# Attention result path: PE transposes in place of the selection matmul, with setup and dispatch work on GpSimd reordered

A Trainium2 kernel in raw Bass, reviewed for correctness before it was run.

## The reference

~~~python
import numpy as np
import jax
import jax.numpy as jnp
def _softmax(x, axis=-1):
    return jax.nn.softmax(x, axis=axis)
def _gelu(x):
    return jax.nn.gelu(x, approximate=True)
def _silu(x):
    return jax.nn.silu(x)
def _sigmoid(x):
    return jax.nn.sigmoid(x)
def _layernorm(x, axis=-1, eps=1e-05):
    m = jnp.mean(x, axis=axis, keepdims=True)
    v = jnp.var(x, axis=axis, keepdims=True)
    return (x - m) / jnp.sqrt(v + eps)
def _scatter_add(tgt, idx, src, axis=0):
    return tgt.at[idx].add(src)
def _segment_sum(src, seg, n):
    return jax.ops.segment_sum(src, seg, n)
kernel_name = 'mk_seq_preln_d1_jaxref_r8_b6a4eb'
def setup_inputs(seed: int=0):
    np.random.seed(seed)
    _w = jnp.asarray
    def _L0_attn_setup():
        import jax, jax.numpy as jnp
        import numpy as np
        K_HEADS = 16
        key = jax.random.key(seed)
        k1, k2 = jax.random.split(key)
        z = jax.random.normal(k1, (2, 256, 128), dtype=jnp.float32)
        W_qkv = jax.random.normal(k2, (384, 128), dtype=jnp.float32) * (1.0 / np.sqrt(128))
        return {'z': z, 'W_qkv': W_qkv}
    _L0_attn_in = _L0_attn_setup()
    def _L0_ffn_setup():
        import jax, jax.numpy as jnp
        import numpy as np
        TOP_K = 2
        CAPACITY = 512
        EPS = 1e-06
        W_SCALE = 0.02
        def _rms(x, w):
            return x * jax.lax.rsqrt(jnp.mean(x * x, axis=-1, keepdims=True) + EPS) * w
        key = jax.random.key(seed)
        ks = jax.random.split(key, 8)
        B, S, H, F, E = (8, 512, 128, 256, 8)
        F4 = F // 4
        return {'hidden_states': jax.random.normal(ks[0], (B, S, H), jnp.float32), 'Wr': jax.random.normal(ks[1], (H, E), jnp.float32) * W_SCALE, 'norm_w': jnp.ones((E, H), jnp.float32), 'Wg': jax.random.normal(ks[2], (E, H, F), jnp.float32) * W_SCALE, 'Wu': jax.random.normal(ks[3], (E, H, F), jnp.float32) * W_SCALE, 'Wd': jax.random.normal(ks[4], (E, F, H), jnp.float32) * W_SCALE, 'f_norm': jnp.ones((H,), jnp.float32), 'fWg': jax.random.normal(ks[5], (H, F4), jnp.float32) * W_SCALE, 'fWu': jax.random.normal(ks[6], (H, F4), jnp.float32) * W_SCALE, 'fWd': jax.random.normal(ks[7], (F4, H), jnp.float32) * W_SCALE}
    _L0_ffn_in = _L0_ffn_setup()
    _d = {'L0_attn_z': _L0_attn_in['z'], 'L0_attn_W_qkv': _L0_attn_in['W_qkv'], 'L0_ffn_Wr': _L0_ffn_in['Wr'], 'L0_ffn_norm_w': _L0_ffn_in['norm_w'], 'L0_ffn_Wg': _L0_ffn_in['Wg'], 'L0_ffn_Wu': _L0_ffn_in['Wu'], 'L0_ffn_Wd': _L0_ffn_in['Wd'], 'L0_ffn_f_norm': _L0_ffn_in['f_norm'], 'L0_ffn_fWg': _L0_ffn_in['fWg'], 'L0_ffn_fWu': _L0_ffn_in['fWu'], 'L0_ffn_fWd': _L0_ffn_in['fWd']}
    _x0 = _d['L0_attn_z']
    _d['L0_attn_z'] = jax.random.normal(jax.random.fold_in(jax.random.key(seed), 1), (4, 1024, 128), dtype=_x0.dtype)
    del _x0
    return _d
def reference(L0_attn_z, L0_attn_W_qkv, L0_ffn_Wr, L0_ffn_norm_w, L0_ffn_Wg, L0_ffn_Wu, L0_ffn_Wd, L0_ffn_f_norm, L0_ffn_fWg, L0_ffn_fWu, L0_ffn_fWd):
    def _L0_attn_ref(z, W_qkv):
        import jax, jax.numpy as jnp
        import numpy as np
        K_HEADS = 16
        b, n, D = z.shape
        k = K_HEADS
        Dh = D // k
        qkv = jnp.einsum('bnd,ed->bne', z, W_qkv)
        qkv = qkv.reshape(b, n, k, 3, Dh).transpose(3, 0, 2, 1, 4)
        q, kk, v = (qkv[0], qkv[1], qkv[2])
        scale = 1.0 / jnp.sqrt(jnp.asarray(Dh, dtype=z.dtype))
        scores = jnp.einsum('bhnd,bhmd->bhnm', q, kk) * scale
        A = jax.nn.softmax(scores, axis=-1)
        out = jnp.einsum('bhnm,bhmd->bhnd', A, v)
        return out.transpose(0, 2, 1, 3).reshape(b, n, D)
    def _L0_ffn_ref(hidden_states, Wr, norm_w, Wg, Wu, Wd, f_norm, fWg, fWu, fWd):
        import jax, jax.numpy as jnp
        import numpy as np
        TOP_K = 2
        CAPACITY = 512
        EPS = 1e-06
        W_SCALE = 0.02
        def _rms(x, w):
            return x * jax.lax.rsqrt(jnp.mean(x * x, axis=-1, keepdims=True) + EPS) * w
        B, S, H = hidden_states.shape
        E = Wr.shape[1]
        N = B * S
        x = hidden_states.reshape(N, H)
        probs = jax.nn.softmax(x @ Wr, axis=-1)
        w_topk, e_topk = jax.lax.top_k(probs, TOP_K)
        e_flat = e_topk.reshape(-1)
        oh = jax.nn.one_hot(e_flat, E, dtype=jnp.int32)
        pos = jnp.take_along_axis(jnp.cumsum(oh, axis=0) - 1, e_flat[:, None], axis=1)[:, 0]
        keep = pos < CAPACITY
        x_rep = jnp.repeat(x, TOP_K, axis=0)
        buf = jnp.zeros((E, CAPACITY, H), x.dtype).at[e_flat, pos].set(x_rep, mode='drop')
        h = _rms(buf, norm_w[:, None, :])
        gate = jax.nn.gelu(jnp.einsum('ech,ehf->ecf', h, Wg), approximate=False)
        up = jnp.einsum('ech,ehf->ecf', h, Wu)
        buf_out = jnp.einsum('ecf,efh->ech', gate * up, Wd) + buf
        exp_out = buf_out[e_flat, jnp.minimum(pos, CAPACITY - 1)]
        contrib = w_topk.reshape(-1)[:, None] * exp_out * keep[:, None].astype(x.dtype)
        combined = x + contrib.reshape(N, TOP_K, H).sum(axis=1)
        overflow = (~keep).reshape(N, TOP_K).any(axis=1)
        fh = _rms(x, f_norm)
        fout = jax.nn.gelu(fh @ fWg, approximate=False) * (fh @ fWu) @ fWd + x
        out = jnp.where(overflow[:, None], fout, combined)
        return out.reshape(B, S, H)
    x = L0_attn_z
    x = x + _L0_attn_ref(_layernorm(x, axis=-1), L0_attn_W_qkv)
    x = x + _L0_ffn_ref(_layernorm(x, axis=-1), L0_ffn_Wr, L0_ffn_norm_w, L0_ffn_Wg, L0_ffn_Wu, L0_ffn_Wd, L0_ffn_f_norm, L0_ffn_fWg, L0_ffn_fWu, L0_ffn_fWd)
    return x
_drawn_inputs = setup_inputs
def setup_inputs(seed=0):
    import zlib
    import numpy as np
    out = dict(_drawn_inputs(seed))
    spreads = {'L0_ffn_norm_w': (1.0, 0.6), 'L0_ffn_f_norm': (1.0, 0.6)}
    factors = {'L0_ffn_Wr': 2.97,
     'L0_ffn_Wg': 8.0,
     'L0_ffn_Wu': 8.0,
     'L0_ffn_Wd': 8.0,
     'L0_ffn_fWg': 8.0,
     'L0_ffn_fWu': 8.0,
     'L0_ffn_fWd': 8.0}
    for name, (base, spread) in spreads.items():
        noise = np.random.default_rng([zlib.crc32(name.encode()), seed]).standard_normal(out[name].shape)
        drawn = base * np.exp(spread * noise) if base else spread * noise
        out[name] = jnp.asarray(drawn.astype(out[name].dtype))
    for name, factor in factors.items():
        out[name] = (out[name] * factor).astype(out[name].dtype)
    return out
~~~

## The kernel before

This version passed the check below.

Parts that the change does not touch are left out, as marked.

~~~python
from contextlib import ExitStack
import concourse.bass as bass
from concourse import mybir
F32 = mybir.dt.float32
BF16 = mybir.dt.bfloat16
U32 = mybir.dt.uint32
ALU = mybir.AluOpType
ACT = mybir.ActivationFunctionType
AX = mybir.AxisListType
P = 128
B, S, D = 4, 1024, 128
N = B * S
H, DH = 16, 8
NPAIR = B * H // 2
TB = S // P
NT = N // P
HALF = 512
NPART = 3
PROD = NPART * NPART * DH
SHIFT = 96
KROWS = SHIFT + NPART
QBUF = 4
PRING = 4
E = 8
CAP = 512
assert E * CAP == NPAIR * P and N == NPAIR * P
CT = CAP // P
F = 256
FT = F // P
F4 = 64
ROW = D + 2
RW = E + 2 * F4
LN_EPS = 1e-5
RMS_EPS = 1e-6
SOFTMAX_SCALE = float(DH) ** -0.5
FAR = 1 << 16
# ... lines 37 to 39 left out
class Chain:
# ... lines 41 to 48 left out
    def __call__(self, ins):
        self.k += 1
        ins.then_inc(self.sem, 1)
        if self.it is None:
            self.eng.wait_ge(self.sem, self.base + self.k)
        else:
            self.eng.wait_ge(self.sem, self.it * self.per + (self.base + self.k))
def run_steps(eng, step, start, first, last, stop, unroll):
    for s in range(start, first):
        step(s, s % unroll, s // unroll)
# ... lines 59 to 69 left out
def attention_moe(nc, z, W_qkv, Wr, norm_w, Wg, Wu, Wd, f_norm, fWg, fWu, fWd, out, debug=None):
    with ExitStack() as ctx:
        def sb(name, shape, dt):
            return ctx.enter_context(nc.sbuf_tensor(name, shape, dt))
        q_parts = nc.dram_tensor("q_parts", (NPART, NPAIR * 2 * DH, S), BF16, kind="Internal").ap()
        k_parts = nc.dram_tensor("k_parts", (NPART, NPAIR * 2 * DH, S), BF16, kind="Internal").ap()
        slots_in = nc.dram_tensor("slots_in", (E * CAP, ROW), F32, kind="Internal").ap()
        tok_out = nc.dram_tensor("tok_out", (N * 2, D), F32, kind="Internal").ap()
# ... lines 78 to 86 left out
        loads = [ctx.enter_context(nc.semaphore(f"loads{u}")) for u in range(QBUF)]
# ... lines 88 to 92 left out
def load_pair(eng, pair, u, qo, ko, q_parts, k_parts, loads):
    for hd in range(2):
        rows = bass.ds(pair * (2 * DH) + hd * DH, DH)
        for i in range(NPART):
            r = i * NPART * DH
            eng.dma_start(qo[u][r:r + NPART * DH, hd, :],
                          q_parts[i:i + 1, rows, :].broadcast_to((NPART, DH, S))).then_inc(loads[u], 16)
            eng.dma_start(ko[u][r:r + NPART * DH, hd, :], k_parts[:, rows, :]).then_inc(loads[u], 16)
def phase_qkv(nc, z, W_qkv, q_parts, k_parts, x, v_all, qo, ko, loads, ident, identb):
    GT = 4
    G = NT // GT
    GC = GT * P
    assert GC == HALF
    with ExitStack() as ctx:
        def sb(name, shape, dt):
            return ctx.enter_context(nc.sbuf_tensor(name, shape, dt))
        def ps(name, shape, dt):
            return ctx.enter_context(nc.psum_tensor(name, shape, dt))
        def sem(name):
            return ctx.enter_context(nc.semaphore(name))
# ... lines 113 to 175 left out
        def _(pool):
            pool.memset(ident[:, :], 0.0).then_inc(masks, 1)
            pool.memset(identb[:, :], 0.0).then_inc(masks, 1)
            pool.wait_ge(masks, 2)
            for m in (ident, identb):
                pool.affine_select(out=m[:, :], in_=m[:, :], compare_op=ALU.not_equal, fill=1.0, base=0,
                                   pattern=[[-1, P]], channel_multiplier=1).then_inc(masks, 1)
            pool.memset(power[:, :], -0.5).then_inc(masks, 1)
            pool.wait_ge(masks, 5)
            def step(s, w, rnd):
# ... lines 186 to 194 left out
                if isinstance(s, int) and s == QBUF - 1:
                    pool.memset(v_all[:, :, :, :, DH:DH + 1], 1.0).then_inc(ones_set, 1)
                    pool.wait_ge(ones_set, 3 * QBUF + 1)
            steps(pool, step)
        @block.scalar
        def _(act):
            def step(s, w, rnd):
                v = 1 - w
                if has(s, -2):
                    for qk in range(2):
                        act.wait_ge(qk_ps, s * 2 + (qk - 3))
                        if not isinstance(s, int) or s >= 4:
                            act.wait_ge(parts_out[w], rnd * (2 * NPART * 16) - (2 * NPART * 16))
                        act.activation(part[:, w, qk, 0, :], ps_qk[:, w, qk, :], ACT.Copy).then_inc(hi_ready, 1)
                    act.wait_ge(v_ps, s - 1)
                    for t in range(GT):
# ... lines 211 to 213 left out
                if has(s, -1):
                    act.wait_ge(zT_ps, s)
                    act.activation(zT[:, v, :], ps_T[:, v, :], ACT.Copy).then_inc(zT_ready, 1)
                if has(s, -2):
                    for qk in range(2):
                        act.wait_ge(rest_ready, s * 2 + (qk - 3))
                        act.activation(part[:, w, qk, 1, :], rest[:, qk, :], ACT.Copy).then_inc(mid_ready, 1)
            steps(act, step)
        @block.vector
# ... lines 223 to 267 left out
        def _(pe):
# ... lines 269 to 274 left out
            def step(s, w, rnd):
                v = 1 - w
                if has(s, -2):
# ... lines 278 to 281 left out
                    for qk in range(2):
                        pe.matmul(ps_qk[:, w, qk, :], wT[:, qk, :, :].rearrange("p h d -> p (h d)"),
                                  zT[:, w, :], start=True, stop=True).then_inc(qk_ps, 1)
                    for t in range(GT):
                        ins = pe.matmul(ps_v[:, w, t, :, :, :].rearrange("p m h d -> p (m h d)"), zT[:, w, t * P:(t + 1) * P],
# ... lines 287 to 296 left out
def phase_attention(nc, q_parts, k_parts, Wr, norm_w, f_norm, fWg, fWu, fWd, slots_in, tok_out, v_all, qo, ko, loads,
                    x, gu_all, overflow, norms, ident, identb):
    with ExitStack() as ctx:
        def sb(name, shape, dt):
            return ctx.enter_context(nc.sbuf_tensor(name, shape, dt))
        def ps(name, shape, dt):
            return ctx.enter_context(nc.psum_tensor(name, shape, dt))
        def sem(name):
            return ctx.enter_context(nc.semaphore(name))
        EROWS = 4
        SFILLS = E * CAP // (P * EROWS)
        att = sb("att", [P, NPAIR, 2, TB, DH], F32)
        empty = sb("empty", [P, EROWS, ROW], F32)
        zeros = sb("zeros", [P, 2 * D], F32)
        vb = sb("vb", [P, 2, TB, 2, DH + 1], F32)
        prob = sb("prob", [P, PRING, 4, HALF], F32)
        avs = sb("avs", [P, HALF], F32)
        nmax = sb("nmax", [P, 2, 2 * TB], F32)
        nrest = sb("nrest", [P, 2, 2 * TB], F32)
        nparts = sb("nparts", [P, 2, NPART, TB], BF16)
        shift_rows = sb("shift_rows", [2 * NPART * TB, P], BF16)
        rden = sb("rden", [P, TB, 2], F32)
        pick = sb("pick", [P, 4, DH + 1], F32)
        norm_rows = sb("norm_rows", [E + 1, D], F32)
        fw_rows = sb("fw_rows", [P, 2 * F4], F32)
        rw = sb("rw", [P, RW], F32)
        before = sb("before", [P, P], BF16)
        ones = sb("ones", [P, P], BF16)
        iota_e = sb("iota_e", [P, E], F32)
        place = sb("place", [P, NT, 2], F32)
        carry = sb("carry", [P, E], F32)
        power = sb("power2", [P, TB], F32)
        sends = [sb(f"send{w}", [P, TB, 2, ROW], F32) for w in range(2)]
        x2T = sb("x2T", [P, S], F32)
        junk = sb("junk", [P, TB, D], F32)
# ... lines 332 to 356 left out
        TG = 4
        NG = NT // TG
        fwd = sb("fwd", [F4, D], F32)
        sh_gelu = sb("sh_gelu", [P, TG, F4], F32)
        sh_gu = sb("sh_gu", [P, TG, F4], F32)
        sh_guT = sb("sh_guT", [F4, 2, TG * P], F32)
        sh_x = sb("sh_x", [P, TG, D], F32)
        room = sb("room", [P, TG], F32)
        ps_s = ps("ps_s", [P, 2, S], F32)
        ps_t = ps("ps_t", [P, 2, HALF], F32)
        ps_av = ps("ps_av", [P, HALF], F32)
        ps_m = ps("ps_m", [P, HALF], F32)
        M_NM = ps_m[0:2 * NPART * TB, 0:P // 2].bitcast(BF16)
        M_AV = ps_m[:, 128:128 + 4 * 4 * (DH + 1)].rearrange("p (c j i) -> p c j i", c=4, j=4)
        filled = sem("filled")
        fills_out = sem("fills_out")
        slots_filled = sem("slots_filled")
        shifts_in = [sem(f"shifts_in{u}") for u in range(QBUF)]
        pick_set = sem("pick_set")
        scores_ready = sem("scores_ready")
        scores_reduced = sem("scores_reduced")
        keyed_ready = sem("keyed_ready")
        prob_ready = sem("prob_ready")
        av_done = sem("av_done")
        av_copied = sem("av_copied")
        v_ready = sem("v_ready")
        nparts_ready = sem("nparts_ready")
        misc_ready = sem("misc_ready")
        result_taken = sem("result_taken")
        rows_copied = sem("rows_copied")
        pool_own = sem("pool_own")
        passed = sem("passed")
        rden_ready = sem("rden_ready")
        av_cleared = sem("av_cleared")
        w_in = sem("w_in2")
        pool_set = sem("pool_set")
        norms_ps = sem("norms_ps")
        norms_ready = sem("norms_ready")
# ... lines 395 to 434 left out
        SIDE = 6
        ROUTED = {3: (0, 3), 4: (3, 6), 5: (6, TB)}
# ... lines 437 to 453 left out
        def _(sp):
            def load(pair, u):
                load_pair(sp, pair, u, qo, ko, q_parts, k_parts, loads)
            def step(s, u, rnd, what):
# ... lines 458 to 475 left out
                if has(s, 0):
                    sp.dma_start(tok_out[bass.ds(s * (2 * P), 2 * P), :].rearrange("(p r) d -> p (r d)", p=P),
                                 zeros[:, :]).then_inc(fills_out, 16)
                if has(s, 1):
# ... lines 480 to 482 left out
                        sp.dma_start(qo[w][SHIFT:SHIFT + NPART, hd, :],
                                     shift_rows[hd * NPART * TB:(hd + 1) * NPART * TB, :]).then_inc(shifts_in[w], 16)
            steps(sp, step, lambda b, r, part: None)
            sp.wait_ge(fills_out, NPAIR * 16)
        @block.gpsimd
        def _(pool):
            pool.memset(zeros[:, :], 0.0).then_inc(filled, 1)
            pool.memset(empty[:, :, 0:D], 0.0)
            pool.memset(empty[:, :, D:ROW], float(FAR)).then_inc(filled, 1)
            pool.memset(pick[:, :, :], 0.0).then_inc(pick_set, 1)
            pool.wait_ge(pick_set, 1)
            pool.affine_select(out=pick[:, :, :], in_=pick[:, :, :], compare_op=ALU.not_equal, fill=1.0, base=0,
                               pattern=[[-32, 4], [-1, DH + 1]], channel_multiplier=1).then_inc(pick_set, 1)
            pool.memset(power[:, :], -0.5).then_inc(pool_set, 1)
            pool.memset(ones[:, :], 1.0).then_inc(pool_set, 1)
            pool.iota(iota_e[:, :], pattern=[[1, E]], base=0, channel_multiplier=0,
                      allow_small_or_imprecise_dtypes=True).then_inc(pool_set, 1)
            pool.iota(place[:, :, :], pattern=[[2 * P, NT], [1, 2]], base=0, channel_multiplier=2,
                      allow_small_or_imprecise_dtypes=True).then_inc(pool_set, 1)
            pool.wait_ge(pool_set, 4)
            pool.affine_select(out=before[:, :], in_=ones[:, :], compare_op=ALU.is_gt, fill=0.0, base=0,
                               pattern=[[1, P]], channel_multiplier=-1).then_inc(pool_set, 1)
            own = Chain(pool, pool_own)
            att_rows = att[:, :, :, :, :].rearrange("p m h t d -> p t (m h) d")
            x_rows = x[:, :, :].rearrange("p t (m d) -> p t m d", d=DH)
            def send_rows(b, tiles):
                w = which(b)[0]
                for t in tiles:
                    for k in range(2):
                        pool.indirect_dma_start(
                            slots_in, bass.IndirectOffsetOnAxis(ap=send_to[w][:, t, k:k + 1], axis=0),
                            sends[w][:, t, k, :], None, bounds_check=E * CAP - 1, oob_is_err=False).then_inc(sent, 16)
            def route(b, r, part=0):
                if part > 0:
                    return
                last = which(b)[0] == 1
                if r == 0:
                    if last:
                        wait_apart(pool, send_ready, b + 1, passed2)
                        send_rows(b - 1, range(0, 4))
                    wait_apart(pool, result_taken, b * TB + (TB + 1), passed2)
                    xb = x_rows[:, bass.ds(b * TB, TB), :, :]
                    pool.tensor_tensor(xb, xb, att_rows[:, :, bass.ds(b * H, H), :], ALU.add).then_inc(result_added, 1)
                    if not last:
                        pool.wait_ge(send_set, 1)
                        pool.wait_ge(slots_filled, SFILLS * 16)
                        wait_apart(pool, send_ready, b + 1, passed2)
                        send_rows(b - 1, range(TB))
                if r == 1:
                    pool.wait_ge(veps_ready, b + 1)
                    pool.tensor_tensor(rstd[:, :], veps[:, :], power[:, :], ALU.pow).then_inc(rstd_ready, 1)
                    if last:
                        send_rows(b - 1, range(4, 6))
                if r == 3:
                    pool.wait_ge(meps_ready, b + 1)
                    pool.tensor_tensor(rs[:, :], meps[:, :], power[:, :], ALU.pow).then_inc(rs_ready, 1)
                    xf = x[:, bass.ds(b * TB, TB), :]
                    pool.tensor_tensor(xf, xf, which(b)[2], ALU.add).then_inc(base_ready, 1)
                    if last:
                        send_rows(b - 1, range(6, TB))
            def step(s, u, rnd, what):
                if what is not None:
                    route(*what)
                if has(s, 1):
                    if not isinstance(s, int) or s > 0:
                        wait_apart(pool, av_done, s * TB, passed)
                    pool.tensor_copy(vb[:, (u + 1) % 2, :, :, :], v_all[:, bass.ds(s + 1, 1), :, :, :]).then_inc(v_ready, 1)
                if has(s, 2):
                    pool.wait_ge(scores_reduced, s * (2 * TB) + 3 * 2 * TB)
                    if not isinstance(s, int) or s > -2:
                        wait_apart(pool, misc_ready, s + 2, passed)
                    m = nmax[:, u % 2, :].rearrange("p (h t) -> p h t", h=2)
# ... lines 555 to 563 left out
            steps(pool, step, route)
            pool.wait_ge(send_ready, B + 1)
            send_rows(B - 1, range(TB))
            pool.wait_ge(sent, (B + 1) * TB * 2 * 16)
        @block.scalar
        def _(act):
            def route(b, r, t):
                w, send, x2 = which(b)
                if r == 2:
# ... lines 573 to 577 left out
                    if t in (1, 6):
                        half = t // 4
                        act.wait_ge(side_ready, b * SIDE + (half + 1))
                        act.activation(x2T[:, half * HALF:(half + 1) * HALF], ps_m[:, :], ACT.Copy).then_inc(side_taken, 1)
                if r in (3, 4, 5) and t >= 6:
                    first, end = ROUTED[r]
# ... lines 584 to 590 left out
                    if t == 7:
                        act.activation(logits[:, first:end, :], got[:, :, 0:E], ACT.Copy).then_inc(side_taken, 1)
                if r == 4 and t < 4:
                    ins = act.activation(send[:, 2 * t:2 * t + 2, 1, 0:D], x2[:, 2 * t:2 * t + 2, :], ACT.Copy)
                    if t == 3:
                        ins.then_inc(x2_copied, 1)
                if r == 6 and t == 3:
                    act.wait_ge(diff_ready, b + 1)
                    act.activation(expo[:, :, :], expo[:, :, :], ACT.Exp).then_inc(expo_ready, 1)
                if r == 6 and t == 6:
                    act.wait_ge(side_ready, b * SIDE + 6)
                    act.activation(counts[:, :], ps_m[:, 0:(TB + 1) * E], ACT.Copy).then_inc(side_taken, 1)
            def step(s, u, rnd, what):
                def copy_av():
                    if has(s, -1):
                        act.wait_ge(av_done, s * TB)
                        at_least(act, misc_ready, s)
                        act.activation(avs[:, :], ps_av[:, :], ACT.Copy).then_inc(av_copied, 1)
                if has(s, 0):
                    for t in range(TB):
                        if not isinstance(s, int) or TB * s + t - PRING >= 0:
                            act.wait_ge(av_done, s * TB + (t - PRING + 1))
                        for j in range(4):
                            if t == 0 and j == 3:
                                copy_av()
                            if j == 2 and what is not None:
                                route(*what, t)
                            act.wait_ge(keyed_ready, s * (4 * TB) + (4 * t + j + 1))
                            act.activation(prob[:, t % PRING, j, :], ps_t[:, j % 2, :], ACT.Exp,
                                           scale=SOFTMAX_SCALE).then_inc(prob_ready, 1)
                else:
                    copy_av()
                    if what is not None:
                        for t in range(TB):
                            route(*what, t)
            steps(act, step, route)
            def shared(g, w, rnd):
                if has_group(g, 1):
                    at_least(act, sh_gu_ready, g + 1)
                    act.activation(sh_gelu[:, :, :], gu_all[:, bass.ds((g + 1) * TG, TG), 0:F4],
                                   ACT.Gelu).then_inc(sh_gelu_ready, 1)
                if has_group(g, 0):
                    act.wait_ge(sh_turned, g + 1)
                    act.activation(sh_guT[:, w, :], ps_t[0:F4, w, :], ACT.Copy).then_inc(sh_guT_ready, 1)
                if has_group(g, -1):
                    act.wait_ge(sh_down, g)
                    act.wait_ge(sh_added, g)
                    act.activation(sh_x[:, :, :], ps_s[:, 1 - w, 0:HALF], ACT.Copy).then_inc(sh_x_ready, 1)
            shared_steps(act, shared)
        @block.vector
        def _(dve):
            dve.memset(ps_av[:, :], 0.0).then_inc(av_cleared, 1)
            dve.memset(carry[:, :], 0.0).then_inc(carry_set, 1)
            dve.memset(sends[0][:, :, :, :], 0.0).then_inc(send_set, 1)
            dve.memset(send_to[0][:, :, :], FAR).then_inc(send_ready, 1)
            dve.sem_inc(result_taken, 1)
            dve.sem_inc(side_taken, 1)
            own = Chain(dve, dve_own)
            CHAIN = 13
            def link(ins):
                own.k += 1
                ins.then_inc(dve_own, 1)
            def linked(b):
                dve.wait_ge(dve_own, b * CHAIN + ((own.k - 1) % CHAIN + 1))
            def route(b, r, k):
                w, send, x2 = which(b)
                at = bass.ds(b * TB, TB)
                if r == 0 and k >= TB:
                    if k == TB:
                        dve.wait_ge(result_added, b + 1)
                    ins = dve.bn_stats(stats[:, k - TB, :], x[:, bass.ds(b * TB + (k - TB), 1), :])
                    if k == 2 * TB - 1:
                        ins.then_inc(stats_done, 1)
                if r == 1 and k == 0:
                    wait_apart(dve, stats_done, b + 1, passed2)
                    for t in range(TB):
                        ins = dve.bn_aggr(mv[:, t, :], stats[:, t, :])
# ... lines 668 to 681 left out
                if r == 3 and k == 0:
                    dve.wait_ge(ss_ready, b + 1)
                    dve.tensor_scalar(meps[:, :], ss[:, :], 1.0 / D, RMS_EPS, ALU.mult, ALU.add).then_inc(meps_ready, 1)
                if r == 6:
                    if k == 0:
# ... lines 687 to 714 left out
                if r == 7:
# ... lines 716 to 748 left out
                    if k == 8:
                        linked(b)
                        link(dve.tensor_scalar(overflow[:, at], both[:, :], -float(FAR), float(FAR), ALU.mult, ALU.add))
                    if k == 9:
                        linked(b)
                        link(dve.tensor_tensor(send[:, :, :, D].bitcast(U32), place[:, at, :],
                                               overflow[:, at].rearrange("p (t a) -> p t a", a=1).broadcast_to((P, TB, 2)),
                                               ALU.add))
                        dve.tensor_tensor(send_to[w][:, :, :], slot[:, :, :], far[:, :, :], ALU.add).then_inc(send_ready, 1)
            def misc(s, u, rnd):
                dve.wait_ge(misc_ready, s + 2)
                if has(s, 1):
                    if not isinstance(s, int) or s >= 0:
                        dve.wait_ge(shifts_in[u], rnd * 32 + 32)
                    dve.tensor_copy(shift_rows[:, :], M_NM).then_inc(rows_copied, 1)
                if has(s, -1):
                    dve.reciprocal(rden4, M_AV[:, :, :, DH]).then_inc(rden_ready, 1)
                    dve.wait_ge(rden_ready, s)
                    dve.tensor_tensor(att[:, bass.ds(s - 1, 1), :, :, :].rearrange("p m h (f c) d -> p (m h f) c d", c=4),
                                      M_AV[:, :, :, 0:DH].rearrange("p c j d -> p j c d"),
                                      rden4.rearrange("p (a c) j -> p j c a", a=1).broadcast_to((P, 4, 4, DH)),
                                      ALU.mult).then_inc(result_taken, 1)
            rden4 = rden[:, :, :].rearrange("p t h -> p (t h)").rearrange("p (c j) -> p c j", j=4)
            def step(s, u, rnd, what):
                if has(s, 2):
                    at_least(dve, nparts_ready, s + 1 if not isinstance(s, int) or s > 0 else 0)
                    for k in range(2 * TB):
                        if k == 6 and not (isinstance(s, int) and s < -1):
                            misc(s, u, rnd)
                        if what is not None:
                            route(*what, k)
                        if k == 9 and isinstance(s, int) and s == 0:
                            dve.wait_ge(norms_ps, 1)
                            dve.tensor_copy(norms[:, :], ps_m[:, 0:E + 1]).then_inc(norms_ready, 1)
                            dve.wait_ge(w_in, 6 * 16)
                            dve.wait_ge(norms_ready, 1)
                            dve.tensor_scalar(rw[:, E:RW], fw_rows[:, :], norms[:, E:E + 1], None,
                                              ALU.mult).then_inc(rw_ready, 1)
                        dve.wait_ge(scores_ready, s * (2 * TB) + (4 * TB + k + 1))
                        dve.tensor_reduce(nmax[:, u % 2, k:k + 1], ps_s[:, k % 2, :], AX.X, ALU.max,
                                          negate=True).then_inc(scores_reduced, 1)
                else:
                    misc(s, u, rnd)
                    if what is not None:
                        for k in range(2 * TB):
                            route(*what, k)
            dve.wait_ge(pool_set, 4)
            dve.wait_ge(carry_set, 1)
            steps(dve, step, route, 2 * TB)
            def per_row(ap):
                return ap.rearrange("p (t a) -> p t a", a=1).broadcast_to((P, TG, D))
            def shared(g, w, rnd):
                if has_group(g, 1):
                    dve.wait_ge(sh_gelu_ready, g + 2)
                    at_least(dve, sh_turned, g + 1)
                    dve.tensor_tensor(sh_gu[:, :, :], sh_gelu[:, :, :], gu_all[:, bass.ds((g + 1) * TG, TG), F4:2 * F4],
                                      ALU.mult).then_inc(sh_gu_ready, 1)
                if has_group(g, -1):
                    dve.wait_ge(sh_added, g)
                    dve.tensor_scalar(room[:, :], overflow[:, bass.ds((g - 1) * TG, TG)], 0.0, None,
                                      ALU.is_equal).then_inc(room_ready, 1)
                    dve.wait_ge(sh_x_ready, g)
                    wait_apart(dve, room_ready, g, passed2)
                    dve.copy_predicated(sh_x[:, :, :], per_row(room[:, :].bitcast(U32)),
                                        zeros[:, 0:D].rearrange("p (a d) -> p a d", a=1).broadcast_to((P, TG, D))
                                        ).then_inc(sh_masked, 1)
                    xt = x[:, bass.ds((g - 1) * TG, TG), :]
                    dve.wait_ge(sh_masked, g)
                    dve.tensor_tensor(xt, xt, sh_x[:, :, :], ALU.add).then_inc(sh_added, 1)
            dve.wait_ge(base_ready, B)
            dve.sem_inc(sh_added, 1)
            shared_steps(dve, shared)
        @block.tensor
        def _(pe):
            pe.wait_ge(pick_set, 2)
            pe.wait_ge(pool_set, 5)
            def scores(s, u, k, n):
                w = (u + 2) % QBUF
                hd, t = k // TB, k % TB
                if n == 0 and (not isinstance(s, int) or s > -2 or k >= 2):
                    pe.wait_ge(scores_reduced, s * (2 * TB) + (4 * TB + k - 1))
                ins = pe.matmul(ps_s[:, k % 2, n * HALF:(n + 1) * HALF], qo[w][0:SHIFT, hd, t * P:(t + 1) * P],
                                ko[w][0:SHIFT, hd, n * HALF:(n + 1) * HALF], start=True, stop=True)
                if n == 1:
                    ins.then_inc(scores_ready, 1)
            def keyed(s, u, t, j):
                hd, half = j // 2, j % 2
                if not isinstance(s, int) or s > 0 or 4 * t + j >= 2:
                    pe.wait_ge(prob_ready, s * (4 * TB) + (4 * t + j - 1))
                pe.matmul(ps_t[:, j % 2, :], ko[u][0:KROWS, hd, t * P:(t + 1) * P],
                          qo[u][0:KROWS, hd, half * HALF:(half + 1) * HALF], start=True, stop=True).then_inc(keyed_ready, 1)
            def values(s, u, t):
                pe.wait_ge(prob_ready, s * (4 * TB) + (4 * t + 4))
# ... lines 842 to 853 left out
            def route(b, r, t):
# ... lines 855 to 858 left out
                if r == 2:
                    wait_apart(pe, x2_ready, b + 1, passed2)
                    half = t // 4
                    for c in range(4):
                        ins = pe.transpose(ps_m[:, c * P:(c + 1) * P], x2[:, 4 * half + c, :], ident[:, :])
                elif r < 6:
                    first, end = ROUTED[r]
                    for c in range(end - first):
                        tile = first + c
                        ins = pe.matmul(ps_m[:, c * RW:(c + 1) * RW], x2T[:, tile * P:(tile + 1) * P], rw[:, :],
                                        start=True, stop=True)
                else:
                    pe.wait_ge(given_ready, b + 1)
                    pe.matmul(ps_m[:, 0:TB * E], before[:, :], given[:, :, :], start=True, stop=False,
                              skip_group_check=True)
                    for j in range(TB):
                        ins = pe.matmul(ps_m[:, (j + 1) * E:(TB + 1) * E].rearrange("p (t e) -> p t e", e=E), ones[:, :],
                                        given[:, j:j + 1, :].broadcast_to((P, TB - j, E)), start=False,
                                        stop=(j == TB - 1), skip_group_check=True)
                ins.then_inc(side_ready, 1)
            def misc(s, u, what):
                if has(s, 0):
                    at_least(pe, rows_copied, s + 1)
                if has(s, -2):
                    pe.wait_ge(result_taken, s)
                if not isinstance(s, int) or s > 0:
                    pe.wait_ge(rw_ready, 1)
                if what is not None:
                    pe.wait_ge(side_taken, side_turns(*what, 2))
                if has(s, 1):
                    pe.wait_ge(nparts_ready, s + 2)
                if has(s, -1):
                    pe.wait_ge(av_copied, s)
                    for c in range(4):
                        ins = pe.matmul(M_AV[:, c, :, :].rearrange("p j i -> p (j i)"), avs[:, c * P:(c + 1) * P],
                                        pick[:, :, :].rearrange("p j i -> p (j i)"), start=True, stop=True)
                if has(s, 1):
                    ins = pe.transpose(M_NM, nparts[:, :, :, :].rearrange("p h a t -> p (h a t)"), identb[:, :])
                ins.then_inc(misc_ready, 1)
            def step(s, u, rnd, what):
                if has(s, 2):
                    w = (u + 2) % QBUF
                    pe.wait_ge(loads[w], (rnd + (u + 2) // QBUF) * 192 + 192)
                if has(s, 0):
                    pe.wait_ge(shifts_in[u], rnd * 32 + 32)
                for t in range(TB):
# ... lines 905 to 924 left out
                    if what is not None and has_turn(what[1], t):
                        if has(s, 1):
                            at_least(pe, rows_copied, s + (2 if t > 2 else 1))
                        pe.wait_ge(result_taken, s + (1 if t > 2 else 0))
                        route(*what, t)
                    if t == 3 and isinstance(s, int) and s == 0:
                        pe.wait_ge(w_in, 6 * 16)
                        pe.wait_ge(rows_copied, 2)
                        pe.transpose(ps_m[:, 0:E + 1], norm_rows[:, :], ident[0:E + 1, 0:E + 1]).then_inc(norms_ps, 1)
            pe.wait_ge(av_cleared, 1)
            steps(pe, step, route)
            def shared(g, w, rnd):
                if has_group(g, 0):
                    wait_apart(pe, sh_gu_ready, g + 1, passed2)
                    for t in range(TG):
                        ins = pe.transpose(ps_t[0:F4, w, t * P:(t + 1) * P], sh_gu[:, t, :], ident[:, :])
# ... lines 941 to 948 left out
def phase_experts(nc, Wg, Wu, Wd, slots_in, tok_out, norms, ident):
    with ExitStack() as ctx:
        def sb(name, shape, dt):
            return ctx.enter_context(nc.sbuf_tensor(name, shape, dt))
        def ps(name, shape, dt):
            return ctx.enter_context(nc.psum_tensor(name, shape, dt))
        def sem(name):
            return ctx.enter_context(nc.semaphore(name))
        NB = 2
# ... lines 958 to 1002 left out
        def _(sp):
            def load_rows(e, w):
                sp.dma_start(rows[:, bass.ds(e, 1), :, :],
                             slots_in[bass.ds(e * CAP, CAP), :].rearrange("(t p) h -> p t h", p=P)).then_inc(rows_in[w], 16)
            def step(s, u, rnd):
                if has(s, 3) and not (isinstance(s, int) and s < -1):
# ... lines 1009 to 1041 left out
        def _(act):
            def step(s, u, rnd):
# ... lines 1044 to 1057 left out
                if has(s, 1):
                    act.wait_ge(turned, s + 2)
                    act.activation(hT[:, (u + 1) % NB, :], ps_h[:, :], ACT.Copy,
                                   scale=norms[:, bass.ds(s + 1, 1)]).then_inc(hT_ready, 1)
            steps(act, step)
        @block.vector
        def _(dve):
# ... lines 1065 to 1067 left out
            def step(s, u, rnd):
                if has(s, 1):
                    dve.wait_ge(rs_ready, s + 2)
                    at_least(dve, turned, s + 1)
                    dve.tensor_tensor(h[:, :, :], rows[:, bass.ds(s + 1, 1), :, 0:D],
                                      per_slot(rs[:, :].rearrange("p (t a) -> p t a", a=1)), ALU.mult).then_inc(h_ready, 1)
                if has(s, 2):
                    dve.wait_ge(ss_ready, s + 3)
                    dve.tensor_scalar(meps[:, :], ss[:, :], 1.0 / D, RMS_EPS, ALU.mult, ALU.add).then_inc(meps_ready, 1)
                if has(s, 0):
                    dve.wait_ge(gelu_ready, s + 1)
                    dve.wait_ge(up_ps, s + 1)
                    dve.tensor_tensor(gu[:, u, :, :], gelu[:, :, :], ps_u[:, :, :], ALU.mult).then_inc(gu_ready, 1)
                if has(s, -1):
                    w = (u + 1) % NB
# ... lines 1083 to 1088 left out
                    dve.tensor_tensor(yrows[w][:, :, :], ysum[:, :, :], per_slot(rows[:, e, :, D + 1].rearrange("p a t -> p t a")),
                                      ALU.mult).then_inc(y_ready, 1)
            steps(dve, step)
        @block.tensor
# ... lines 1093 to 1122 left out
def phase_combine(nc, tok_out, x, out):
    with ExitStack() as ctx:
        def sb(name, shape, dt):
            return ctx.enter_context(nc.sbuf_tensor(name, shape, dt))
        def sem(name):
            return ctx.enter_context(nc.semaphore(name))
        TG = 4
        NG = NT // TG
# ... lines 1131 to 1159 left out
_INS = ['L0_attn_z', 'L0_attn_W_qkv', 'L0_ffn_Wr', 'L0_ffn_norm_w', 'L0_ffn_Wg', 'L0_ffn_Wu', 'L0_ffn_Wd',
        'L0_ffn_f_norm', 'L0_ffn_fWg', 'L0_ffn_fWu', 'L0_ffn_fWd']
_OUTS = [((B, S, D), 'float32')]
def kernel(**inputs):
# ... lines 1164 to 1169 left out
    for name in _INS:
        a = _np.ascontiguousarray(inputs[name])
        arrays[f"in_{name}_dram"] = a
        args.append(nc.dram_tensor(f"in_{name}_dram", a.shape, _mybir.dt.from_np(a.dtype), kind="ExternalInput").ap())
    for i, (shape, dtype) in enumerate(_OUTS):
        dt = _mybir.dt.from_np(_np.dtype(dtype))
        args.append(nc.dram_tensor(f"out_{i}_dram", shape, dt, kind="ExternalOutput").ap())
# ... lines 1177 to 1180 left out
~~~

## The change

The four packed groups of the attention accumulator are turned to query-major layout by plain PE transposes against the existing identity. This removes the `pick` matrix and its setup. `avs` and the accumulator copy shrink to the 105 rows that carry data, and VectorE normalises each head-half straight from the transposed block. GpSimd takes over clearing `sends[0]`, and in the last batch it issues the residual add before spreading the previous batch's row sends over three turns. TensorE waits for the constants only at its first misc turn, so the first scores can start earlier.

~~~diff
--- before.py
+++ after.py
@@ -309,15 +309,14 @@
         empty = sb("empty", [P, EROWS, ROW], F32)
         zeros = sb("zeros", [P, 2 * D], F32)
         vb = sb("vb", [P, 2, TB, 2, DH + 1], F32)
         prob = sb("prob", [P, PRING, 4, HALF], F32)
-        avs = sb("avs", [P, HALF], F32)
+        avs = sb("avs", [3 * 32 + DH + 1, HALF], F32)
         nmax = sb("nmax", [P, 2, 2 * TB], F32)
         nrest = sb("nrest", [P, 2, 2 * TB], F32)
         nparts = sb("nparts", [P, 2, NPART, TB], BF16)
         shift_rows = sb("shift_rows", [2 * NPART * TB, P], BF16)
         rden = sb("rden", [P, TB, 2], F32)
-        pick = sb("pick", [P, 4, DH + 1], F32)
         norm_rows = sb("norm_rows", [E + 1, D], F32)
         fw_rows = sb("fw_rows", [P, 2 * F4], F32)
         rw = sb("rw", [P, RW], F32)
         before = sb("before", [P, P], BF16)
@@ -366,14 +365,14 @@
         ps_t = ps("ps_t", [P, 2, HALF], F32)
         ps_av = ps("ps_av", [P, HALF], F32)
         ps_m = ps("ps_m", [P, HALF], F32)
         M_NM = ps_m[0:2 * NPART * TB, 0:P // 2].bitcast(BF16)
-        M_AV = ps_m[:, 128:128 + 4 * 4 * (DH + 1)].rearrange("p (c j i) -> p c j i", c=4, j=4)
+        AVR = 3 * 32 + DH + 1
+        M_AV = ps_m[:, P // 2:P // 2 + 4 * AVR].rearrange("p (c r) -> p c r", c=4)
         filled = sem("filled")
         fills_out = sem("fills_out")
         slots_filled = sem("slots_filled")
         shifts_in = [sem(f"shifts_in{u}") for u in range(QBUF)]
-        pick_set = sem("pick_set")
         scores_ready = sem("scores_ready")
         scores_reduced = sem("scores_reduced")
         keyed_ready = sem("keyed_ready")
         prob_ready = sem("prob_ready")
@@ -488,18 +487,15 @@
         def _(pool):
             pool.memset(zeros[:, :], 0.0).then_inc(filled, 1)
             pool.memset(empty[:, :, 0:D], 0.0)
             pool.memset(empty[:, :, D:ROW], float(FAR)).then_inc(filled, 1)
-            pool.memset(pick[:, :, :], 0.0).then_inc(pick_set, 1)
-            pool.wait_ge(pick_set, 1)
-            pool.affine_select(out=pick[:, :, :], in_=pick[:, :, :], compare_op=ALU.not_equal, fill=1.0, base=0,
-                               pattern=[[-32, 4], [-1, DH + 1]], channel_multiplier=1).then_inc(pick_set, 1)
             pool.memset(power[:, :], -0.5).then_inc(pool_set, 1)
             pool.memset(ones[:, :], 1.0).then_inc(pool_set, 1)
             pool.iota(iota_e[:, :], pattern=[[1, E]], base=0, channel_multiplier=0,
                       allow_small_or_imprecise_dtypes=True).then_inc(pool_set, 1)
             pool.iota(place[:, :, :], pattern=[[2 * P, NT], [1, 2]], base=0, channel_multiplier=2,
                       allow_small_or_imprecise_dtypes=True).then_inc(pool_set, 1)
+            pool.memset(sends[0][:, :, :, :], 0.0).then_inc(send_set, 1)
             pool.wait_ge(pool_set, 4)
             pool.affine_select(out=before[:, :], in_=ones[:, :], compare_op=ALU.is_gt, fill=0.0, base=0,
                                pattern=[[1, P]], channel_multiplier=-1).then_inc(pool_set, 1)
             own = Chain(pool, pool_own)
@@ -516,31 +512,31 @@
                 if part > 0:
                     return
                 last = which(b)[0] == 1
                 if r == 0:
-                    if last:
-                        wait_apart(pool, send_ready, b + 1, passed2)
-                        send_rows(b - 1, range(0, 4))
                     wait_apart(pool, result_taken, b * TB + (TB + 1), passed2)
                     xb = x_rows[:, bass.ds(b * TB, TB), :, :]
                     pool.tensor_tensor(xb, xb, att_rows[:, :, bass.ds(b * H, H), :], ALU.add).then_inc(result_added, 1)
-                    if not last:
+                    if last:
+                        wait_apart(pool, send_ready, b + 1, passed2)
+                        send_rows(b - 1, range(0, 1))
+                    else:
                         pool.wait_ge(send_set, 1)
                         pool.wait_ge(slots_filled, SFILLS * 16)
                         wait_apart(pool, send_ready, b + 1, passed2)
                         send_rows(b - 1, range(TB))
                 if r == 1:
                     pool.wait_ge(veps_ready, b + 1)
                     pool.tensor_tensor(rstd[:, :], veps[:, :], power[:, :], ALU.pow).then_inc(rstd_ready, 1)
                     if last:
-                        send_rows(b - 1, range(4, 6))
+                        send_rows(b - 1, range(1, 5))
                 if r == 3:
                     pool.wait_ge(meps_ready, b + 1)
                     pool.tensor_tensor(rs[:, :], meps[:, :], power[:, :], ALU.pow).then_inc(rs_ready, 1)
                     xf = x[:, bass.ds(b * TB, TB), :]
                     pool.tensor_tensor(xf, xf, which(b)[2], ALU.add).then_inc(base_ready, 1)
                     if last:
-                        send_rows(b - 1, range(6, TB))
+                        send_rows(b - 1, range(5, TB))
             def step(s, u, rnd, what):
                 if what is not None:
                     route(*what)
                 if has(s, 1):
@@ -604,9 +600,9 @@
                 def copy_av():
                     if has(s, -1):
                         act.wait_ge(av_done, s * TB)
                         at_least(act, misc_ready, s)
-                        act.activation(avs[:, :], ps_av[:, :], ACT.Copy).then_inc(av_copied, 1)
+                        act.activation(avs[:, :], ps_av[0:AVR, :], ACT.Copy).then_inc(av_copied, 1)
                 if has(s, 0):
                     for t in range(TB):
                         if not isinstance(s, int) or TB * s + t - PRING >= 0:
                             act.wait_ge(av_done, s * TB + (t - PRING + 1))
@@ -640,9 +636,8 @@
         @block.vector
         def _(dve):
             dve.memset(ps_av[:, :], 0.0).then_inc(av_cleared, 1)
             dve.memset(carry[:, :], 0.0).then_inc(carry_set, 1)
-            dve.memset(sends[0][:, :, :, :], 0.0).then_inc(send_set, 1)
             dve.memset(send_to[0][:, :, :], FAR).then_inc(send_ready, 1)
             dve.sem_inc(result_taken, 1)
             dve.sem_inc(side_taken, 1)
             own = Chain(dve, dve_own)
@@ -761,14 +756,16 @@
                     if not isinstance(s, int) or s >= 0:
                         dve.wait_ge(shifts_in[u], rnd * 32 + 32)
                     dve.tensor_copy(shift_rows[:, :], M_NM).then_inc(rows_copied, 1)
                 if has(s, -1):
-                    dve.reciprocal(rden4, M_AV[:, :, :, DH]).then_inc(rden_ready, 1)
+                    dve.reciprocal(rden4, M_AV[:, :, DH::32]).then_inc(rden_ready, 1)
                     dve.wait_ge(rden_ready, s)
-                    dve.tensor_tensor(att[:, bass.ds(s - 1, 1), :, :, :].rearrange("p m h (f c) d -> p (m h f) c d", c=4),
-                                      M_AV[:, :, :, 0:DH].rearrange("p c j d -> p j c d"),
-                                      rden4.rearrange("p (a c) j -> p j c a", a=1).broadcast_to((P, 4, 4, DH)),
-                                      ALU.mult).then_inc(result_taken, 1)
+                    for j in range(4):
+                        half = j % 2 * (TB // 2)
+                        ins = dve.tensor_tensor(att[:, bass.ds(s - 1, 1), j // 2, half:half + TB // 2, :],
+                                                M_AV[:, :, 32 * j:32 * j + DH],
+                                                rden4[:, :, j:j + 1].broadcast_to((P, 4, DH)), ALU.mult)
+                    ins.then_inc(result_taken, 1)
             rden4 = rden[:, :, :].rearrange("p t h -> p (t h)").rearrange("p (c j) -> p c j", j=4)
             def step(s, u, rnd, what):
                 if has(s, 2):
                     at_least(dve, nparts_ready, s + 1 if not isinstance(s, int) or s > 0 else 0)
@@ -819,10 +816,8 @@
             dve.sem_inc(sh_added, 1)
             shared_steps(dve, shared)
         @block.tensor
         def _(pe):
-            pe.wait_ge(pick_set, 2)
-            pe.wait_ge(pool_set, 5)
             def scores(s, u, k, n):
                 w = (u + 2) % QBUF
                 hd, t = k // TB, k % TB
                 if n == 0 and (not isinstance(s, int) or s > -2 or k >= 2):
@@ -876,8 +871,10 @@
                                         given[:, j:j + 1, :].broadcast_to((P, TB - j, E)), start=False,
                                         stop=(j == TB - 1), skip_group_check=True)
                 ins.then_inc(side_ready, 1)
             def misc(s, u, what):
+                if isinstance(s, int) and s == -1:
+                    pe.wait_ge(pool_set, 5)
                 if has(s, 0):
                     at_least(pe, rows_copied, s + 1)
                 if has(s, -2):
                     pe.wait_ge(result_taken, s)
@@ -889,10 +886,9 @@
                     pe.wait_ge(nparts_ready, s + 2)
                 if has(s, -1):
                     pe.wait_ge(av_copied, s)
                     for c in range(4):
-                        ins = pe.matmul(M_AV[:, c, :, :].rearrange("p j i -> p (j i)"), avs[:, c * P:(c + 1) * P],
-                                        pick[:, :, :].rearrange("p j i -> p (j i)"), start=True, stop=True)
+                        ins = pe.transpose(M_AV[:, c, :], avs[:, c * P:(c + 1) * P], ident[0:AVR, 0:AVR])
                 if has(s, 1):
                     ins = pe.transpose(M_NM, nparts[:, :, :, :].rearrange("p h a t -> p (h a t)"), identb[:, :])
                 ins.then_inc(misc_ready, 1)
             def step(s, u, rnd, what):
~~~

## The check

The check is the build for the chip, then a run in the instruction-level simulator with its race detector on. The run must end, and the outputs must be finite and agree with the reference within bounds. The ways it can end:

A. it passes
B. a data race: two accesses to the same memory (SBUF, PSUM or DRAM) that nothing orders, a PSUM bank conflict among them
C. a semaphore race: a wait that different increments can meet, or an increment or clear that is not ordered with a wait and can change what the wait sees
D. deadlock or hang: instructions wait on each other for ever, whether the build finds the cycle, the simulator stops, or the run times out
E. NaN or inf turns up in an output or on the way
F. wrong values: finite, but they differ from the reference by more than the check allows
G. a read of memory that was never written or still holds another tile's data, or an access out of bounds
H. the build refuses the kernel: no space, an operand or instruction that the hardware rules do not allow, or a check of the builder such as low-precision accumulation
I. the chip stops the program with an error

## The review, before the run

**Layout of `ps_m`.** `M_NM` takes fp32 columns 0 to 63. `M_AV` starts at `P // 2` = 64 and takes 4 × 105 = 420 columns, ending at 484 of 512. The two do not overlap and stay in one bank. `M_AV` now covers more of the columns the routing matmuls use. Those turns were already serialised as whole-bank turns. `misc` waits `side_taken`, and `route` waits `result_taken` and, while `has(s, 1)`, `rows_copied`. The norms transpose at s = 0 runs before any `M_AV` write, and later `misc` turns wait `rw_ready`.

**Transpose shapes.** `avs[:, c * P:(c + 1) * P]` is [105, 128], the identity slice is [105, 105] and `M_AV[:, c, :]` is [128, 105]. This is the same form as the existing `pe.transpose(ps_m[:, 0:E + 1], norm_rows[:, :], ident[0:E + 1, 0:E + 1])`, which also has an odd width. Data and output are both fp32, and nothing accumulates. Block c = 1 starts at column 169, which is element-aligned.

**Uninitialised rows.** Rows 32j + 9 to 32j + 31 are never results. `dve.memset(ps_av[:, :], 0.0)` clears them, and PE still waits `av_cleared`. The copy fills all 105 rows of `avs`, and the last useful row is 96 + 8 = 104.

**Index mapping.** `DH::32` on 105 gives 8, 40, 72 and 104, which is four denominators matching `rden4` [P, 4, 4]. The old code wrote `p (m h f) c d` with j = 2h + f and t = 4f + c. The new code uses head `j // 2` and tiles from `j % 2 * (TB // 2)`, read as (j % 2) × 4, with c running over the four tiles. It is the same placement.

**Operand rank.** The `att` slice is [P, 1, 4, 8] against [P, 4, 8] inputs. The passing kernel already mixes ranks this way: `dve.tensor_tensor(h[:, :, :], rows[:, bass.ds(s + 1, 1), :, 0:D], ...)` and the `vb` / `v_all` copy. Only one input is in PSUM.

**`result_taken`.** It still rises once per pair, on the last of four in-order VectorE instructions. The `bn_stats` run ending in `stats_done` uses the same pattern. The four outputs are disjoint, and `rden_ready` orders the reciprocal before all four. PE rewrites the bank only after `result_taken`.

**`avs` hand-over.** The `av_copied` wait and the `av_done` / `misc_ready` waits are unchanged.

**Constants.** `pool_set` still receives power, ones, iota_e and place, then `before`, making 5. PE waits for 5 in `misc` at s = -1. VectorE waits `misc_ready` ≥ 1 in that step, so this turn exists, and it precedes the r = 6 matmuls that use `before` and `ones`. GpSimd reaches 5 without needing PE, so no cycle forms. `ident` is made in the earlier phase.

**`sends[0]`.** The memset is now on GpSimd and increments `send_set` once. GpSimd waits `send_set` before the first indirect sends. Batch 0's normalised rows need `rstd_ready`, which GpSimd issues at r = 1 after that wait. The cross-engine write order is therefore kept. VectorE's initial `send_to[0]` memset still gives `send_ready` its first count.

**Last-batch sends.** Tiles 0–1, 1–5 and 5–8 cover all eight exactly once. The total stays (B + 1) × TB × 2 × 16 = 1280, which matches the final wait. `send_ready` ≥ b + 1 is waited at r = 0 before any of them. The preceding `result_taken` wait is the one non-last batches already use, and VectorE's progress to it does not depend on these sends. The last batch fills `sends[1]`, so delaying reads of `sends[0]` is harmless.

**Least trust.** The stepped slice `M_AV[:, :, DH::32]` has no precedent in the shown code. A builder that rounded its length down would get 3 against 4 and refuse. NumPy-like indexing gives 4. The rank-4 output is the second point.

**Numerics.** Each selected value passes unchanged through the transpose, then the same reciprocal and multiply follow.

Chances: A 86%, B 3%, C 1%, D 2%, E 1%, F 2%, G 1%, H 4%, I 0%.
Forecast: A

## The result

The version passed the check.

## Which parts matter

Each of these was run through the same check:

- the change without its part at lines 608 to 770 (from `act.activation(avs[:, :], ps_av[:, :], ACT.Copy).then_inc(av_copied, 1`) of the kernel before: was refused by the build ("AssertionError: activation partition size mismatch: AP[0] has 105 partitions, AP[1] has 128 partitions /   line 622, in _: steps(act, step, route) /   line 441, in steps: step(i * QBUF + (1 + u), (1 + u) % QBUF, i + (1 + u) // QBUF, None)")

## Why

**Result.** The whole change passed the build, the simulator and the race detector. One partial version was also run. Everything else below is argued from the printed lines.

**The accumulator copy must shrink with its buffer.** `avs` now has `3 * 32 + DH + 1` = 105 rows, and the copy reads `ps_av[0:AVR, :]`, also 105. With the part that begins at the `act.activation(avs[:, :], ps_av[:, :], ACT.Copy)` line left out, the old copy put 128 partitions into 105. The build refused it: "AP[0] has 105 partitions, AP[1] has 128 partitions". That run ended at this mismatch, so it says nothing about the rest of the same part.

**The bank has no room for full 128-column blocks.** `M_NM` takes fp32 columns 0 to 63 of the 512-column `ps_m`. Four blocks of 105 from column 64 end at 484. Two slips would overrun the bank (not run):
- Full 128-row transposes would end at 64 + 512 = 576.
- Keeping the old start of 128 would end at 548.

**The row count must reach 105.** Group j has its data at rows 32j to 32j + 7 and its denominator at row 32j + 8, so the last denominator is row 104. `M_AV[:, :, DH::32]` therefore gives 8, 40, 72 and 104, matching the four columns of `rden4`. With `AVR` at 104 the slice would have three entries against four (not run).

**Placement.** The old store mapped j to (head, half) and tile to 4 × half + c. The new loop writes head `j // 2` and tiles from `j % 2 * (TB // 2)`, with c over the four tiles. Exchanging `//` and `%` would keep every shape legal and swap results between heads and halves (not run).

**Unused rows.** Rows between the groups pass through the transpose too. `dve.memset(ps_av[:, :], 0.0)` writes them first, and TensorE still waits `av_cleared`.

**Reuse of `ps_m`.** `result_taken` starts at 1 and rises once per pair, on the last of four VectorE instructions. In `misc` at step s, TensorE waits `result_taken` ≥ s, so pairs 0 to s − 2 have been read before pair s − 1's block is written. An increment inside the j loop would raise it four times per pair and let TensorE overwrite the bank early (not run).

**`sends[0]` and its new writer.** GpSimd clears it and raises `send_set` once. GpSimd waits for that before the sends that read it. Later writers of the tile come after `rstd_ready`, which GpSimd issues one turn later. The last step of that chain goes through lines left out, but the race detector raised nothing.

**Sends in the last batch.** Ranges 0–1, 1–5 and 5–8 cover eight tiles once. The final wait stays at 5 × 8 × 2 × 16 = 1280. A gap in the ranges would leave that wait unmet (not run).

**Constants.** TensorE now waits `pool_set` ≥ 5 in `misc` at s = −1, ahead of the r = 6 matmuls, the printed TensorE code that reads `before` and `ones`.

**Not settled.** No run isolates the GpSimd reordering, the later `pool_set` wait or the new VectorE loop. No timing is shown.

## On a chip

No chip run is shown. By the Trainium skill's PSUM page, engines touching one bank and quadrant together raise a collision error, so on a chip the whole-bank turns on `ps_m` rest on the semaphores quoted above. The four VectorE instructions covered by one `result_taken` increment rest on VectorE finishing in order. The skill's TensorE page calls the VectorE queue strict FIFO; that the instructions also complete in that order is inferred from it.

## The review in hindsight

The forecast was right. The deciding step was working the new geometry in numbers: `M_AV` ends at 484 of 512, `DH::32` on 105 rows gives four denominators, and the head and tile mapping equals the old rearrangement. Counting `result_taken` once per pair and summing the send ranges to 1280 answered the suspicion of an early overwrite of the bank and that of a final wait left unmet.

The place given least trust, the stepped slice `M_AV[:, :, DH::32]`, built and ran, as did the rank-4 output. The review showed that the chosen layout fits, but did not say that 128-row blocks or the old start of 128 would not. It checked that the copy fills all 105 rows of `avs`, but did not name the tie between the two lines that the partial run exposed. Neither omission affected the forecast.

## What to carry to other kernels

When a buffer is narrowed, follow it to every instruction that names it whole: here a copy left at 128 partitions against a 105-row tile was refused by the build. When a PSUM region is laid out anew, add the widths against the 512 fp32 columns of a bank and evaluate each stepped slice by hand. When one compute instruction becomes several on one in-order engine, check that the semaphore still rises as often as its waits count, and that the increment on the last of them covers the earlier ones. DMAs do not complete in order, so this does not carry over in general to a split DMA.
